# A change to a kernel

A Trainium2 kernel in Tile for eight cores. Each change is traced through the code before it is run; then its result is given, and at the end why.

## The inputs

From the reference program:

~~~python
kernel_name = 'mk_macaron_d1_jaxref_r4_8deaf8'
~~~

The reference program's inputs, by name, type and shape, before any split over the cores:

~~~text
L0_attn_h: bfloat16 [2, 2048, 256]
L0_attn_down_w: bfloat16 [64, 256]
L0_attn_up_w: bfloat16 [256, 64]
L0_attn_conv_w: bfloat16 [3, 64, 4]
L0_attn_conv_b: bfloat16 [3, 64]
L0_attn_Wr_w: bfloat16 [3, 64, 64]
L0_attn_Wr_b: bfloat16 [3, 64]
L0_attn_Wi_w: bfloat16 [3, 64, 64]
L0_attn_Wi_b: bfloat16 [3, 64]
L0_attn_log_a: bfloat16 [3, 64]
L0_attn_out_w: bfloat16 [3, 64, 64]
L0_attn_norm_w: bfloat16 [3, 64]
L0_ffn_Wr: bfloat16 [256, 8]
L0_ffn_br: bfloat16 [8]
L0_ffn_ln_g: bfloat16 [256]
L0_ffn_ln_b: bfloat16 [256]
L0_ffn_W1: bfloat16 [8, 256, 1024]
L0_ffn_b1: bfloat16 [8, 1024]
L0_ffn_W2: bfloat16 [8, 1024, 256]
L0_ffn_b2: bfloat16 [8, 256]
~~~

## The kernel

This version passes the check below. Lines that stand in the diff are not repeated here, as marked.

~~~python
# ... lines 1 to 5 stand in the diff
I32 = mybir.dt.int32
A = mybir.AluOpType
AF = mybir.ActivationFunctionType
AX = mybir.AxisListType
ET = mybir.EngineType
G8 = [list(range(8))]
NE, NL, CH, D, F, T = 8, 3, 64, 256, 1024, 512
def input_shard_spec():
    return {"L0_attn_h": (None, ("core_a", "core_b", "hbm"), None)}
def bc(ap, axis, n):
    u = ap.unsqueeze(axis)
    s = list(u.shape)
    s[axis] = n
    return u.to_broadcast(s)
def kernel(tc, ins, outs):
    nc = tc.nc
    out = outs[0]
    h_in = ins["L0_attn_h"]
    V, S, P, PE = nc.vector, nc.scalar, nc.gpsimd, nc.tensor
    I = {k.replace("L0_", ""): v[:] for k, v in ins.items()}
    import contextlib
    with contextlib.ExitStack() as stk:
        cp = stk.enter_context(tc.sbuf_pool(name="cp", bufs=1))
        wk = stk.enter_context(tc.sbuf_pool(name="wk", bufs=2))
        psz = stk.enter_context(tc.psum_pool(name="psz", bufs=3))
        psy = stk.enter_context(tc.psum_pool(name="psy", bufs=2))
        psm = stk.enter_context(tc.psum_pool(name="psm", bufs=3))
        def ct(shape, dt, name):
# ... lines 34 to 73 stand in the diff
        P.memset(ident[:], 0.0)
        P.affine_select(out=ident[:], in_=ident[:], compare_op=A.not_equal, fill=1.0, base=0,
                        pattern=[[-1, 128]], channel_multiplier=1)
        identh = ct([128, 128], F16, "identh")
        P.tensor_copy(identh[:], ident[:])
        tri = ct([128, 128], BF, "tri")
        P.memset(tri[:], 0.0)
        P.affine_select(out=tri[:], in_=tri[:], compare_op=A.is_ge, fill=1.0, base=0,
                        pattern=[[-1, 128]], channel_multiplier=1)
        onesbd = ct([128, 128], BF, "onesbd")
        P.memset(onesbd[:], 0.0)
        P.memset(onesbd[0:64, 0:64], 1.0 / 64)
        P.memset(onesbd[64:128, 64:128], 1.0 / 64)
        iot_i = ct([128, T], I32, "iot_i")
        P.iota(iot_i[:], [[1, T]], base=0, channel_multiplier=0)
        iot = ct([128, T], F16, "iot")
        P.tensor_copy(iot[:], iot_i[:])
        pio_i = ct([128, 4], I32, "pio_i")
        P.iota(pio_i[:], [[128, 4]], base=0, channel_multiplier=1)
        pio = ct([128, 4], F32, "pio")
        P.tensor_copy(pio[:], pio_i[:])
        io8_i = ct([128, NE], I32, "io8_i")
# ... lines 96 to 108 stand in the diff
                PE.transpose(dst_ps[o], i, ident[:n, :n])
        csum_ps = psm.tile([128, 512], F32, name="m")
        for k in range(2):
            PE.matmul(csum_ps[:, :NE], ones[:], wr_sb[:, k, :], start=(k == 0), stop=(k == 1))
        csum = ct([128, NE], F32, "csum")
        V.tensor_copy(csum[:], csum_ps[:, :NE])
        vt_ps = psm.tile([128, 1024], BF, name="m")
        PE.transpose(vt_ps[:, :84], vec[:], ident[:84, :84])
        vT = ct([128, 84], F32, "vT")
        V.tensor_copy(vT[:], vt_ps[:, :84])
        b1c = lambda e, t: vT[:, e * 8 + t:e * 8 + t + 1]
        b2c = lambda e, t: vT[:, 64 + e * 2 + t:64 + e * 2 + t + 1]
        gc = lambda t: vT[:, 80 + t:81 + t]
        bcl = lambda t: vT[:, 82 + t:83 + t]
        def attn_prep():
            dwT = ct([128, 2, CH], BF, "dwT")
            ps = psm.tile([128, 1024], BF, name="m")
            for k in range(2):
                PE.transpose(ps[:, k * CH:k * CH + CH], dwn[:, k * 128:k * 128 + 128], ident[:CH, :CH])
            P_eng = V
            P_eng.tensor_copy(dwT[:], ps[:, :128].rearrange("p (k c) -> p k c", k=2))
            upT = ct([128, D], BF, "upT")
            ps = psm.tile([128, 1024], BF, name="m")
            for k in range(2):
                PE.transpose(ps[:, k * 128:k * 128 + 128], upn[:, k].rearrange("p j c -> p (j c)"), ident[:])
            V.tensor_copy(upT[:], ps[:, :D])
            WT = ct([128, 3, NL, 128], BF, "WT")
            for q in range(3):
                ps = psm.tile([128, 1024], BF, name="m")
                for l in range(NL):
                    PE.transpose(ps[:, l * 128:l * 128 + 128], bdn[:, q, l, :], ident[:])
                V.tensor_copy(WT[:, q], ps[:, :NL * 128].rearrange("p (l c) -> p l c", l=NL))
            ps = psm.tile([128, 1024], BF, name="m")
            PE.transpose(ps[:, :15], avn[:].rearrange("r j c -> r (j c)"), ident[:15, :15])
            av = ct([128, 15], F32, "av")
            V.tensor_copy(av[:], ps[:, :15])
            cb_bf = ct([128, NL], BF, "cb_bf")
            V.tensor_copy(cb_bf[:], av[:, 0:3])
            fw = ct([128, 3, NL, 4, 128], BF, "fw")
            for l in range(NL):
                for q in range(2):
                    P.tensor_tensor(fw[:, q, l], bc(WT[:, q, l, :], 1, 4), bc(cw[:, l, :], 2, 128), op=A.mult)
                P.tensor_tensor(fw[:, 2, l], bc(ident[:], 1, 4), bc(cw[:, l, :], 2, 128), op=A.mult)
            ps = psm.tile([128, 512], F32, name="m")
            for l in range(NL):
                for q in range(2):
                    PE.matmul(ps[:, l * 2 + q:l * 2 + q + 1], WT[:, q, l, :], cb_bf[:, l:l + 1], start=True, stop=True)
            nb = ct([128, NL, 2], F32, "nb")
            V.tensor_tensor(nb[:], ps[:, :6].rearrange("p (l q) -> p l q", q=2),
                            av[:, 3:9].rearrange("p (q l) -> p l q", q=2), op=A.add)
            V.tensor_scalar(nb[:], nb[:], -1.0, None, op0=A.mult)
            la = av[:, 9:12]
            t = [ct([128, NL], F32, f"ls{i}") for i in range(6)]
            V.tensor_scalar(t[0][:], la, -1.0, None, op0=A.mult)
            V.tensor_tensor(t[0][:], t[0][:], la, op=A.min)
            S.activation(t[1][:], t[0][:], AF.Exp)
            V.tensor_scalar(t[2][:], t[1][:], 1.0, None, op0=A.add)
            S.activation(t[3][:], t[2][:], AF.Ln)
            V.tensor_scalar(t[2][:], t[2][:], -1.0, 1e-30, op0=A.add, op1=A.add)
            V.reciprocal(t[2][:], t[2][:])
            V.tensor_scalar(t[3][:], t[3][:], 1e-30, None, op0=A.add)
            V.tensor_tensor(t[3][:], t[3][:], t[2][:], op=A.mult)
# ... lines 171 to 178 stand in the diff
            for c in range(4):
                V.bn_stats(st[:, c, :], x[:, c, :])
# ... lines 181 to 214 stand in the diff
            V.tensor_tensor(key[:], lt_[:], bc(mx[:], 2, NE), op=A.is_ge)
            V.tensor_tensor(key[:], key[:], bc(io8[:], 1, 4), op=A.mult)
            km = ct([128, 4], F32, nm + "km")
            V.tensor_reduce(km[:], key[:], axis=AX.X, op=A.max)
            ol = ct([128, 4, 2, NE], BF, nm + "ol")
            V.tensor_tensor(ol[:, :, 0, :], key[:], bc(km[:], 2, NE), op=A.is_equal)
            V.tensor_tensor(ol[:, :, 1, :], bc(km[:], 2, NE), bc(io8[:], 1, 4), op=A.is_gt)
            cn_ps = psm.tile([128, 2 * NE], F32, name="m")
            for c in range(4):
                PE.matmul(cn_ps[:], ones[:], ol[:, c].rearrange("p a e -> p (a e)"), start=(c == 0), stop=(c == 3))
            ii = ct([1, 2 * NE], I32, nm + "ii")
            V.tensor_scalar(ii[:, :NE], cn_ps[0:1, :NE], 1.0, None, op0=A.max)
            V.tensor_copy(ii[:, NE:], cn_ps[0:1, NE:])
            pos_ps = psm.tile([128, 4, NE], F32, name="m")
            PE.matmul(pos_ps[:], tri[:], ol[:, :, 0, :], start=True, stop=False)
            for s in range(1, 4):
                PE.matmul(pos_ps[:, s:, :], ones[:], ol[:, :4 - s, 0, :], start=False, stop=False)
            for c in range(4):
                PE.matmul(pos_ps[:], ones[:], bc(ol[:, c, 1, :], 1, 4), start=False, stop=(c == 3))
            pm = ct([128, 4, NE], F32, nm + "pm")
# ... lines 235 to 248 stand in the diff
                    PE.matmul(ds_ps[:], xn[:, c, k * 128:k * 128 + 128], Pm[:, c, :], start=(c == 0), stop=(c == 3))
                if k == 0:
                    V.tensor_scalar(xsT[:, k, :512], ds_ps[:], gc(k), bcl(k), op0=A.mult, op1=A.add)
                else:
                    S.activation(xsT[:, k, :512], ds_ps[:], AF.Identity, bias=bcl(k), scale=gc(k))
            slh = ct([128, 4], F16, nm + "slh")
            V.tensor_copy(slh[:], slot[:])
            sb_ps = psm.tile([128, 512], F32, name="m")
            for c in range(4):
                PE.matmul(sb_ps[:, c * 128:c * 128 + 128], slh[:, c:c + 1].to_broadcast([128, 128]), identh[:], start=True, stop=True)
            sb = ct([128, T], F16, "f_sb")
            S.activation(sb[:], sb_ps[:], AF.Copy)
            PT = ct([128, 4, T], BF, "f_PT")
            for st in range(4):
                P.tensor_scalar(PT[:, st, :], sb[:], pio[:, st:st + 1], None, op0=A.is_equal)
            ge = ct([128, 4, NE], F32, nm + "ge")
            V.tensor_tensor(ge[:], lt_[:], bc(mx[:], 2, NE), op=A.subtract)
            S.activation(ge[:], ge[:], AF.Exp)
            gt = ct([128, 4], F32, nm + "gt")
            V.tensor_reduce(gt[:], ge[:], axis=AX.X, op=A.add)
            V.reciprocal(gt[:], gt[:])
            V.tensor_scalar(gt[:], gt[:], 0.5, None, op0=A.mult)
# ... lines 271 to 285 stand in the diff
            def up(e):
                for et, eng in engs.items():
                    eng.move_shape([shp(et, e)], [[(1, vals[et][e])]])
                hT = wk.tile([128, 8, 512], BF, name="hT")
                hts[e] = hT
                xs = wk.tile([128, 2, 512], BF, name="xs")
                V.tensor_copy(xs[:], xsT[:, :, bass.ds(vals[ET.DVE][NE + e], 512)])
                for t in range(8):
                    z = psz.tile([128, 512], F32, name="z")
                    for k in range(2):
                        PE.matmul(z[:].shape_from_register(shp(ET.PE, e)), w1[e][:, k, t * 128:t * 128 + 128],
                                  xs[:, k, :].shape_from_register(shp(ET.PE, e)),
                                  start=(k == 0), stop=(k == 1))
                    if t % 2 == 0:
                        V.tensor_scalar(hT[:, t, :].shape_from_register(shp(ET.DVE, e)),
                                        z[:].shape_from_register(shp(ET.DVE, e)), b1c(e, t), 0.0, op0=A.add, op1=A.max)
                    else:
                        S.activation(hT[:, t, :].shape_from_register(shp(ET.Activation, e)),
                                     z[:].shape_from_register(shp(ET.Activation, e)), AF.Relu, bias=b1c(e, t))
            def down(e):
                hT = hts[e]
                yw = yws[e % 2]
                for k in range(2):
                    y = psy.tile([128, 512], F32, name="y")
                    for t in range(8):
                        PE.matmul(y[:].shape_from_register(shp(ET.PE, e)), w2[e][:, t, k * 128:k * 128 + 128],
                                  hT[:, t, :].shape_from_register(shp(ET.PE, e)), start=(t == 0), stop=(t == 7))
                    if k == 0:
                        V.tensor_scalar(yw[:, k, :].shape_from_register(shp(ET.DVE, e)), y[:].shape_from_register(shp(ET.DVE, e)),
                                        b2c(e, k), None, op0=A.add)
                    else:
                        S.activation(yw[:, k, :].shape_from_register(shp(ET.Activation, e)), y[:].shape_from_register(shp(ET.Activation, e)),
                                     AF.Identity, bias=b2c(e, k))
                V.tensor_copy(ysT[:, :, bass.ds(vals[ET.DVE][NE + e], 512)], yw[:])
            for e in range(NE):
# ... lines 321 to 326 stand in the diff
            for st in range(4):
                for k in range(2):
                    PE.transpose(yt_ps[:, st * 256 + k * 128:st * 256 + k * 128 + 128], ysT[:, k, st * 128:st * 128 + 128], ident[:])
            V.tensor_copy(ys[:, 0:2], yt_ps[:, :512].rearrange("p (s d) -> p s d", s=2))
            S.activation(ys[:, 2:4], yt_ps[:, 512:].rearrange("p (s d) -> p s d", s=2), AF.Copy)
            for c in range(4):
# ... lines 333 to 349 stand in the diff
                PE.transpose(xl_ps[:, k * 512 + c * 128:k * 512 + c * 128 + 128], xl[:, c, k * 128:k * 128 + 128], ident[:])
# ... lines 351 to 438 stand in the diff
~~~

## The check

Each version is built for the chip and then run in the instruction-level simulator with its race detector on. The run must end, and the outputs must be finite and agree with the reference within bounds. A version can fail by a data race, a semaphore race, a deadlock, NaN or inf, wrong values, a read of memory that it has not written, or a refusal by the build. The simulator fills memory that was never written with NaN and refuses most reads of bytes that still belong to an earlier tile. Tile gives a tile its slot at its first write; tiles of one tag take their slots in the order in which the code first writes them, while other ready work may be reordered; a deadlock over slots is found when the kernel is built.

## Change 1, to the kernel above

~~~diff
--- before.py
+++ after.py
@@ -1,5 +1,7 @@
 from concourse import mybir
 import concourse.bass as bass
+from concourse.libnrt import PhysicalAddress, get_dma_mask_from_physical, logical_to_physical_core_id
+NOSYNC = mybir.DependencyInfo(mybir.DependencyClass.NoSync, mybir.DependencyReason.DATA)
 BF = mybir.dt.bfloat16
 F16 = mybir.dt.float16
 F32 = mybir.dt.float32
@@ -34,40 +36,44 @@
             return cp.tile(shape, dt, name=name)
         S.preload_act_table_set("natural_log_exp_and_others")
         pid = nc.vector.partition_id()
+        ld = nc.sync.dma_start
         x_in = ct([128, 4, D], BF, "x_in")
-        nc.sync.dma_start(out=x_in[:], in_=h_in.rearrange("b (c p) d -> p (b c) d", p=128))
+        ld(out=x_in[:], in_=h_in.rearrange("b (c p) d -> p (b c) d", p=128))
         wr_sb = ct([128, 2, NE], BF, "wr_sb")
-        nc.scalar.dma_start(out=wr_sb[:], in_=I["ffn_Wr"].rearrange("(k p) e -> p k e", p=128))
+        ld(out=wr_sb[:], in_=I["ffn_Wr"].rearrange("(k p) e -> p k e", p=128))
         br_sb = ct([128, NE], BF, "br_sb")
-        nc.scalar.dma_start(out=br_sb[:], in_=I["ffn_br"].partition_broadcast(128))
+        ld(out=br_sb[:], in_=I["ffn_br"].partition_broadcast(128))
         vec = ct([84, 128], BF, "vec")
-        nc.scalar.dma_start(out=vec[0:64, :], in_=I["ffn_b1"].rearrange("e (t p) -> (e t) p", p=128))
-        nc.scalar.dma_start(out=vec[64:80, :], in_=I["ffn_b2"].rearrange("e (t p) -> (e t) p", p=128))
-        nc.scalar.dma_start(out=vec[80:82, :], in_=I["ffn_ln_g"].rearrange("(t p) -> t p", p=128))
-        nc.scalar.dma_start(out=vec[82:84, :], in_=I["ffn_ln_b"].rearrange("(t p) -> t p", p=128))
+        ld(out=vec[0:64, :], in_=I["ffn_b1"].rearrange("e (t p) -> (e t) p", p=128))
+        ld(out=vec[64:80, :], in_=I["ffn_b2"].rearrange("e (t p) -> (e t) p", p=128))
+        ld(out=vec[80:82, :], in_=I["ffn_ln_g"].rearrange("(t p) -> t p", p=128))
+        ld(out=vec[82:84, :], in_=I["ffn_ln_b"].rearrange("(t p) -> t p", p=128))
         w1 = [ct([128, 2, F], BF, f"w1_{e}") for e in range(NE)]
         w2 = [ct([128, 8, D], BF, f"w2_{e}") for e in range(NE)]
-        for e in range(NE):
-            nc.sync.dma_start(out=w1[e][:], in_=I["ffn_W1"][e].rearrange("(k p) f -> p k f", p=128))
-            nc.sync.dma_start(out=w2[e][:], in_=I["ffn_W2"][e].rearrange("(k p) d -> p k d", p=128))
+        def ld_expert(e):
+            ld(out=w1[e][:], in_=I["ffn_W1"][e].rearrange("(k p) f -> p k f", p=128))
+            ld(out=w2[e][:], in_=I["ffn_W2"][e].rearrange("(k p) d -> p k d", p=128))
+        for e in range(4):
+            ld_expert(e)
         dwn = ct([CH, D], BF, "dwn")
-        nc.scalar.dma_start(out=dwn[:], in_=I["attn_down_w"])
+        ld(out=dwn[:], in_=I["attn_down_w"])
         upn = ct([128, 2, 2, CH], BF, "upn")
         for j in range(2):
-            nc.scalar.dma_start(out=upn[:, :, j, :], in_=I["attn_up_w"].rearrange("(k p) c -> p k c", p=128))
+            ld(out=upn[:, :, j, :], in_=I["attn_up_w"].rearrange("(k p) c -> p k c", p=128))
         bdn = ct([128, 3, NL, 128], BF, "bdn")
         P.memset(bdn[:], 0.0)
         for q, nm in enumerate(("attn_Wr_w", "attn_Wi_w", "attn_out_w")):
             for j in range(2):
-                nc.scalar.dma_start(out=bdn[64 * j:64 * j + 64, q, :, 64 * j:64 * j + 64],
-                                    in_=I[nm].rearrange("l o i -> o l i"))
+                ld(out=bdn[64 * j:64 * j + 64, q, :, 64 * j:64 * j + 64], in_=I[nm].rearrange("l o i -> o l i"))
         cw = ct([128, NL, 4], BF, "cw")
         for j in range(2):
-            nc.scalar.dma_start(out=cw[64 * j:64 * j + 64], in_=I["attn_conv_w"].rearrange("l c k -> c l k"))
+            ld(out=cw[64 * j:64 * j + 64], in_=I["attn_conv_w"].rearrange("l c k -> c l k"))
         avn = ct([15, 2, CH], BF, "avn")
         for q, nm in enumerate(("attn_conv_b", "attn_Wr_b", "attn_Wi_b", "attn_log_a", "attn_norm_w")):
             for j in range(2):
-                nc.scalar.dma_start(out=avn[3 * q:3 * q + 3, j, :], in_=I[nm])
+                ld(out=avn[3 * q:3 * q + 3, j, :], in_=I[nm])
+        for e in range(4, NE):
+            ld_expert(e)
         ones = ct([128, 128], BF, "ones")
         P.memset(ones[:], 1.0)
         ident = ct([128, 128], BF, "ident")
@@ -96,13 +102,22 @@
         P.iota(io8_i[:], [[-1, NE]], base=8, channel_multiplier=0)
         io8 = ct([128, NE], F32, "io8")
         P.tensor_copy(io8[:], io8_i[:])
-        cst = ct([128, 4], F32, "cst")
-        P.memset(cst[:, 0:1], 1e-5)
-        P.memset(cst[:, 1:2], 1e-10)
-        P.memset(cst[:, 2:3], 1e-6)
-        P.memset(cst[:, 3:4], 1.0)
         zer = ct([128, 256], F32, "zer")
         P.memset(zer[:], 0.0)
+        g0 = ct([128, 9, 3], BF, "g0")
+        P.memset(g0[:, 0, :], 0.0)
+        gs = [ct([128, 9, 6], F32, f"g{l}") for l in range(NL)]
+        Sxs = [ct([128, 10], F32, f"Sx{l}") for l in range(NL)]
+        for l in range(NL):
+            P.memset(gs[l][:, 0, :], 0.0)
+            P.memset(Sxs[l][:, 0:2], 0.0)
+        xsT = ct([128, 2, 1024], BF, "f_xsT")
+        P.memset(xsT[:, :, 512:], 0.0)
+        ysT = ct([128, 2, 1024], BF, "f_ysT")
+        yws = [ct([128, 2, 512], BF, f"f_yw{j}") for j in range(2)]
+        for j in range(2):
+            P.memset(yws[j][:], 0.0)
+        ev = [ct([128, 8, D], BF, f"ev{c}") for c in range(4)]
         def transposes(dst_ps, srcs):
             for o, i in srcs:
                 n = i.shape[0]
@@ -171,8 +186,21 @@
             V.tensor_tensor(t[3][:], t[3][:], t[1][:], op=A.mult)
             V.tensor_scalar(t[4][:], la, 0.0, None, op0=A.min)
             V.tensor_tensor(t[4][:], t[4][:], t[3][:], op=A.subtract)
-            V.tensor_scalar(t[5][:], t[4][:], 8.0, None, op0=A.mult)
-            return dict(dwT=dwT, upT=upT, WT=WT, fw=fw, nb=nb, ca=t[5], cb=av[:, 0:3], nw=av[:, 12:15])
+            V.tensor_scalar(t[5][:], t[4][:], -8.0, 1e-19, op0=A.mult, op1=A.max)
+            S.activation(t[5][:], t[5][:], AF.Ln)
+            uw_ps = psm.tile([128, 512], F32, name="m")
+            for k in range(2):
+                PE.matmul(uw_ps[:, :NE], upn[:, k].rearrange("p j c -> p (j c)"), wr_sb[:, k, :], start=(k == 0), stop=(k == 1))
+            for k in range(2):
+                PE.matmul(uw_ps[:, NE:NE + 1], upn[:, k].rearrange("p j c -> p (j c)"), ones[:, 0:1], start=(k == 0), stop=(k == 1))
+            usum = ct([128, 1], F32, "usum")
+            V.tensor_scalar(usum[:], uw_ps[:, NE:NE + 1], 1.0 / D, None, op0=A.mult)
+            UW = ct([128, NE + 1], BF, "UW")
+            ucs = ct([128, NE], F32, "ucs")
+            V.tensor_scalar(ucs[:], csum[:], usum[:, 0:1], None, op0=A.mult)
+            V.tensor_tensor(UW[:, :NE], uw_ps[:, :NE], ucs[:], op=A.subtract)
+            V.tensor_copy(UW[:, NE:], usum[:])
+            return dict(dwT=dwT, upT=upT, WT=WT, fw=fw, nb=nb, lca=t[5], cb=av[:, 0:3], nw=av[:, 12:15], UW=UW)
         def ln_stats(x, nm):
             st = ct([128, 4, 6], F32, nm + "st")
             mv = ct([128, 4, 2], F32, nm + "mv")
@@ -181,34 +209,14 @@
             for c in range(4):
                 V.bn_aggr(mv[:, c, :], st[:, c, :])
             return mv
-        def rstd_of(mv, nm, scale, bias_ap):
+        def rstd_of(var, nm, scale, bias, pw=-0.5):
             r = ct([128, 4], F32, nm)
-            S.activation(r[:], mv[:, :, 1], AF.Ln, bias=bias_ap, scale=scale)
-            S.activation(r[:], r[:], AF.Exp, scale=-0.5)
+            S.activation(r[:], var, AF.Ln, bias=bias, scale=scale)
+            S.activation(r[:], r[:], AF.Exp, scale=pw)
             return r
         reg_reason = "token counts and their prefix sums, at most 512 by construction"
-        def ffn(x, xb, n, res_dtype, out_tile, final_cb):
+        def ffn(n, lt_, xn, r2, x, outs_, mid_cb, final_cb):
             nm = f"f{n}_"
-            xt_ps = psm.tile([128, 1024], BF, name="m")
-            for k in range(2):
-                for c in range(4):
-                    PE.transpose(xt_ps[:, k * 512 + c * 128:k * 512 + c * 128 + 128], xb[:, c, k * 128:k * 128 + 128], ident[:])
-            xT = ct([128, 2, T], BF, "f_xT")
-            S.activation(xT[:, 0], xt_ps[:, :512], AF.Copy)
-            S.activation(xT[:, 1], xt_ps[:, 512:], AF.Copy)
-            mv = ln_stats(x, nm)
-            r1 = rstd_of(mv, nm + "r1", 1.0, cst[:, 0:1])
-            r2 = rstd_of(mv, nm + "r2", 1.0 + 1e-5, cst[:, 1:2])
-            lg_ps = psm.tile([128, 4, NE], F32, name="m")
-            for c in range(4):
-                for k in range(2):
-                    PE.matmul(lg_ps[:, c, :], xT[:, k, c * 128:c * 128 + 128], wr_sb[:, k, :], start=(k == 0), stop=(k == 1))
-            lt_ = ct([128, 4, NE], F32, nm + "l")
-            tmp = ct([128, 4, NE], F32, nm + "tmp")
-            V.tensor_tensor(tmp[:], bc(csum[:], 1, 4), bc(mv[:, :, 0], 2, NE), op=A.mult)
-            V.tensor_tensor(tmp[:], lg_ps[:], tmp[:], op=A.subtract)
-            V.tensor_tensor(tmp[:], tmp[:], bc(r1[:], 2, NE), op=A.mult)
-            V.tensor_tensor(lt_[:], tmp[:], bc(br_sb[:], 1, 4), op=A.add)
             mx = ct([128, 4], F32, nm + "mx")
             V.tensor_reduce(mx[:], lt_[:], axis=AX.X, op=A.max)
             key = ct([128, 4, NE], F32, nm + "key")
@@ -235,14 +243,9 @@
             V.tensor_tensor(pm[:], pos_ps[:], ol[:, :, 0, :], op=A.mult)
             slot = ct([128, 4], F32, nm + "slot")
             V.tensor_reduce(slot[:], pm[:], axis=AX.X, op=A.add)
-            xn = ct([128, 4, D], BF, "f_xn")
-            for c in range(4):
-                V.tensor_scalar(xn[:, c, :], x[:, c, :], mv[:, c, 0:1], r2[:, c:c + 1], op0=A.subtract, op1=A.mult)
             Pm = ct([128, 4, T], BF, "f_P")
             for c in range(4):
-                V.tensor_scalar(Pm[:, c, :], iot[:], slot[:, c:c + 1], None, op0=A.is_equal)
-            xsT = ct([128, 2, 1024], BF, "f_xsT")
-            P.memset(xsT[:, :, 512:], 0.0)
+                lastP = V.tensor_scalar(Pm[:, c, :], iot[:], slot[:, c:c + 1], r2[:, c:c + 1], op0=A.is_equal, op1=A.mult)
             for k in range(2):
                 ds_ps = psz.tile([128, 512], F32, name="z")
                 for c in range(4):
@@ -271,15 +274,14 @@
             engs = {ET.PE: PE, ET.Activation: S, ET.DVE: V}
             vals = {}
             for et, eng in engs.items():
-                _, vv = nc.values_load_multi_w_load_instructions(
+                li, vv = nc.values_load_multi_w_load_instructions(
                     ii[0:1, :], engines=[et], min_val=0, max_val=512,
                     skip_runtime_bounds_check_because=reg_reason)
                 vals[et] = vv
-            ysT = ct([128, 2, 1024], BF, "f_ysT")
+                if et == ET.DVE:
+                    for q in li:
+                        tc.add_manual_dep(getattr(q, "ins", q), lastP.ins.name, NOSYNC, reason="P first")
             hts = {}
-            yws = [ct([128, 2, 512], BF, f"f_yw{j}") for j in range(2)]
-            for j in range(2):
-                P.memset(yws[j][:], 0.0)
             def shp(et, e):
                 r = engs[et].shape_register(n * NE + e)
                 return r
@@ -321,6 +323,8 @@
                 up(e)
                 if e > 0:
                     down(e - 1)
+                if e == 4 and mid_cb is not None:
+                    mid_cb()
             down(NE - 1)
             ys = ct([128, 4, D], BF, "f_ys")
             yt_ps = psm.tile([128, 1024], BF, name="m")
@@ -333,17 +337,55 @@
                 cb_ps = psy.tile([128, 512], F32, name="y")
                 for st in range(4):
                     PE.matmul(cb_ps[:, :D], PT[:, st, c * 128:c * 128 + 128], ys[:, st, :], start=(st == 0), stop=(st == 3))
-                V.scalar_tensor_tensor(out_tile[:, c, :], cb_ps[:, :D], gt[:, c:c + 1], x[:, c, :], op0=A.mult, op1=A.add)
+                V.scalar_tensor_tensor(outs_[c], cb_ps[:, :D], gt[:, c:c + 1], x[:, c, :], op0=A.mult, op1=A.add)
                 if final_cb is not None:
                     final_cb(c)
+        def logits(raw_minus_mean, r1, nm):
+            l_ = ct([128, 4, NE], F32, nm + "l")
+            V.tensor_tensor(l_[:], raw_minus_mean[:], bc(r1[:], 2, NE), op=A.mult)
+            V.tensor_tensor(l_[:], l_[:], bc(br_sb[:], 1, 4), op=A.add)
+            return l_
+        xt_ps = psm.tile([128, 1024], BF, name="m")
+        for k in range(2):
+            for c in range(4):
+                PE.transpose(xt_ps[:, k * 512 + c * 128:k * 512 + c * 128 + 128], x_in[:, c, k * 128:k * 128 + 128], ident[:])
+        xT = ct([128, 2, T], BF, "f_xT")
+        S.activation(xT[:, 0], xt_ps[:, :512], AF.Copy)
+        S.activation(xT[:, 1], xt_ps[:, 512:], AF.Copy)
+        mv = ln_stats(x_in, "f0_")
+        r1 = rstd_of(mv[:, :, 1], "f0_r1", 1.0, 1e-5)
+        r2 = rstd_of(mv[:, :, 1], "f0_r2", 1.0 + 1e-5, 1e-10)
+        lg_ps = psm.tile([128, 4, NE], F32, name="m")
+        for c in range(4):
+            for k in range(2):
+                PE.matmul(lg_ps[:, c, :], xT[:, k, c * 128:c * 128 + 128], wr_sb[:, k, :], start=(k == 0), stop=(k == 1))
+        tmp = ct([128, 4, NE], F32, "f0_tmp")
+        V.tensor_tensor(tmp[:], bc(csum[:], 1, 4), bc(mv[:, :, 0], 2, NE), op=A.mult)
+        V.tensor_tensor(tmp[:], lg_ps[:], tmp[:], op=A.subtract)
+        xn = ct([128, 4, D], BF, "f_xn")
+        nmn = ct([128, 4], F32, "f0_nm")
+        V.tensor_scalar(nmn[:], mv[:, :, 0], -1.0, None, op0=A.mult)
+        for c in range(4):
+            S.activation(xn[:, c, :], x_in[:, c, :], AF.Identity, bias=nmn[:, c:c + 1])
         x1 = ct([128, 4, D], F32, "x1")
-        ffn(x_in, x_in, 0, F32, x1, None)
-        W = attn_prep()
-        mv = ln_stats(x1, "a")
-        ra = rstd_of(mv, "ra", 1.0, cst[:, 0:1])
+        W = {}
+        sta = ct([128, 4, 6], F32, "ast")
+        mva = ct([128, 4, 2], F32, "amv")
+        def x1_done(c):
+            V.bn_stats(sta[:, c, :], x1[:, c, :])
+        ffn(0, logits(tmp, r1, "f0_"), xn, r2, x_in, [x1[:, c, :] for c in range(4)],
+            lambda: W.update(attn_prep()), x1_done)
+        for c in range(4):
+            V.bn_aggr(mva[:, c, :], sta[:, c, :])
+        ra = rstd_of(mva[:, :, 1], "ra", 1.0, 1e-5)
+        nma = ct([128, 4], F32, "nma")
+        V.scalar_tensor_tensor(nma[:], mva[:, :, 0], -1.0, ra[:], op0=A.mult, op1=A.mult)
         xl = ct([128, 4, D], BF, "xl")
         for c in range(4):
-            V.tensor_scalar(xl[:, c, :], x1[:, c, :], mv[:, c, 0:1], ra[:, c:c + 1], op0=A.subtract, op1=A.mult)
+            if c % 2 == 0:
+                V.tensor_scalar(xl[:, c, :], x1[:, c, :], mva[:, c, 0:1], ra[:, c:c + 1], op0=A.subtract, op1=A.mult)
+            else:
+                S.activation(xl[:, c, :], x1[:, c, :], AF.Identity, bias=nma[:, c:c + 1], scale=ra[:, c:c + 1])
         xl_ps = psm.tile([128, 1024], BF, name="m")
         for k in range(2):
             for c in range(4):
@@ -351,88 +393,133 @@
         xlT = ct([128, 2, T], BF, "xlT")
         S.activation(xlT[:, 0], xl_ps[:, :512], AF.Copy)
         V.tensor_copy(xlT[:, 1], xl_ps[:, 512:])
-        x0_ps = psm.tile([128, 512], F32, name="m")
+        x0_ps = psy.tile([128, 512], F32, name="y")
         for b in range(2):
             for k in range(2):
                 PE.matmul(x0_ps[64 * b:64 * b + 64, :256], W["dwT"][:, k, :], xlT[:, k, b * 256:b * 256 + 256], start=(k == 0), stop=(k == 1))
         X = wk.tile([128, 259], BF, name="X")
-        g0 = ct([128, 9, 3], BF, "g0")
-        P.memset(g0[:, 0, :], 0.0)
         V.tensor_copy(X[:, 3:259], x0_ps[:, :256])
         with tc.collective(replica_groups=G8, shared_outs=[g0[:, 1:9, :]], sems=1) as cc:
             (recv,) = cc.sems
             inc = cc.remote_dma_broadcast_einops(g0[:, 1:9, :], X[:, 256:259], remote_sem=recv, repeat="R p f -> S p R f")
             cc.wait_inc(recv, inc, acquire=[g0[:, 1:9, :]])
         V.tensor_copy(X[:, 0:3], g0[:, bass.ds(pid, 1), :].squeeze(1))
+        sda = rstd_of(mva[:, :, 1], "sda", 1.0, 1e-5, 0.5)
+        lb_ps = psm.tile([128, 4, NE], F32, name="m")
+        for c in range(4):
+            for k in range(2):
+                PE.matmul(lb_ps[:, c, :], xlT[:, k, c * 128:c * 128 + 128], wr_sb[:, k, :], start=(k == 0), stop=(k == 1))
+        lbase = ct([128, 4, NE], F32, "lbase")
+        V.tensor_tensor(lbase[:], lb_ps[:], bc(sda[:], 2, NE), op=A.mult)
         for l in range(NL):
-            zz = psz.tile([128, 512], F32, name="z")
-            for q in range(2):
+            zr = psz.tile([128, 512], F32, name="z")
+            zi = psz.tile([128, 512], F32, name="z")
+            zc = psz.tile([128, 512], F32, name="z")
+            for q, z in ((0, zr), (1, zi), (2, zc)):
                 for k in range(4):
-                    PE.matmul(zz[:, q * 256:q * 256 + 256], W["fw"][:, q, l, k, :], X[:, k:k + 256], start=(k == 0), stop=(k == 3))
-            xc = psz.tile([128, 512], F32, name="z")
-            for k in range(4):
-                PE.matmul(xc[:, :256], W["fw"][:, 2, l, k, :], X[:, k:k + 256], start=(k == 0), stop=(k == 3))
-            ee = wk.tile([128, 512], F32, name="ee")
-            for q in range(2):
-                S.activation(ee[:, q * 256:q * 256 + 256], zz[:, q * 256:q * 256 + 256], AF.Exp, bias=W["nb"][:, l, q:q + 1], scale=-1.0)
-            V.tensor_scalar(ee[:], ee[:], 1e19, None, op0=A.min)
-            S.activation(ee[:], ee[:], AF.Ln, bias=cst[:, 3:4])
-            r = wk.tile([128, 256], F32, name="r")
-            S.activation(r[:], ee[:, :256], AF.Exp, scale=-1.0)
+                    PE.matmul(z[:, :256], W["fw"][:, q, l, k, :], X[:, k:k + 256], start=(k == 0), stop=(k == 3))
+            er = wk.tile([128, 256], F32, name="er")
+            ei = wk.tile([128, 256], F32, name="ei")
+            S.activation(er[:], zr[:, :256], AF.Exp, bias=W["nb"][:, l, 0:1], scale=-1.0)
+            V.tensor_scalar(er[:], er[:], 1e19, None, op0=A.min)
+            S.activation(ei[:], zi[:, :256], AF.Exp, bias=W["nb"][:, l, 1:2], scale=-1.0)
+            V.tensor_scalar(ei[:], ei[:], 1e19, None, op0=A.min)
+            S.activation(er[:], er[:], AF.Ln, bias=1.0)
+            u = wk.tile([128, 256], F32, name="u")
+            S.activation(u[:], er[:], AF.Exp, scale=-1.0, bias=W["lca"][:, l:l + 1])
+            q_ = wk.tile([128, 256], F32, name="q_")
+            S.activation(q_[:], u[:], AF.Exp, scale=-2.0)
+            V.tensor_scalar(q_[:], q_[:], -1.0, -1e-19, op0=A.add, op1=A.min)
             a = wk.tile([128, 256], F32, name="a")
-            S.activation(a[:], r[:], AF.Exp, scale=W["ca"][:, l:l + 1])
-            q_ = wk.tile([128, 256], F32, name="q_")
-            V.scalar_tensor_tensor(q_[:], a[:], -1.0, a[:], op0=A.mult, op1=A.mult)
-            V.tensor_scalar(q_[:], q_[:], 1.0, 1e-30, op0=A.add, op1=A.max)
-            S.activation(q_[:], q_[:], AF.Ln)
-            HA = wk.tile([128, 2, 256], F32, name="HA")
-            V.tensor_tensor_scan(HA[:, 1, :], a[:], zer[:], 1.0, op0=A.mult, op1=A.add)
-            V.scalar_tensor_tensor(q_[:], q_[:], 0.5, ee[:, 256:], op0=A.mult, op1=A.subtract)
-            S.activation(q_[:], q_[:], AF.Exp)
-            V.scalar_tensor_tensor(q_[:], xc[:, :256], W["cb"][:, l:l + 1], q_[:], op0=A.add, op1=A.mult)
-            V.tensor_tensor_scan(HA[:, 0, :], a[:], q_[:], 0.0, op0=A.mult, op1=A.add)
-            snd = wk.tile([128, 6], F32, name="snd")
-            V.tensor_copy(snd[:].rearrange("p (a f) -> p a f", a=2), HA[:, :, 253:256])
-            g = wk.tile([128, 9, 6], F32, name=f"g{l}")
-            P.memset(g[:, 0, :], 0.0)
+            S.activation(a[:], u[:], AF.Exp, scale=-1.0)
+            S.activation(ei[:], ei[:], AF.Ln, bias=1.0)
+            S.activation(ei[:], ei[:], AF.Exp, scale=-1.0)
+            S.activation(q_[:], q_[:], AF.Ln, scale=-1.0)
+            S.activation(q_[:], q_[:], AF.Exp, scale=0.5)
+            Ac = wk.tile([128, 256], F32, name="Ac")
+            HA = wk.tile([128, 259], F32, name="HA")
+            V.tensor_tensor_scan(Ac[:], a[:], zer[:], 1.0, op0=A.mult, op1=A.add)
+            V.tensor_copy(HA[:, 256:259], Ac[:, 253:256])
+            Ab = wk.tile([128, 256], BF, name="Ab")
+            P.tensor_copy(Ab[:], Ac[:])
+            ix = wk.tile([128, 256], F32, name="ix")
+            V.scalar_tensor_tensor(ix[:], zc[:, :256], W["cb"][:, l:l + 1], ei[:], op0=A.add, op1=A.mult)
+            V.tensor_tensor(ix[:], ix[:], q_[:], op=A.mult)
+            V.tensor_tensor_scan(HA[:, 0:256], a[:], ix[:], 0.0, op0=A.mult, op1=A.add)
+            g, Sx = gs[l], Sxs[l]
             with tc.collective(replica_groups=G8, shared_outs=[g[:, 1:9, :]], sems=1) as cc:
                 (recv,) = cc.sems
-                inc = cc.remote_dma_broadcast_einops(g[:, 1:9, :], snd[:], remote_sem=recv, repeat="R p f -> S p R f")
+                inc = cc.remote_dma_broadcast_einops(g[:, 1:9, :], HA[:, 253:259], remote_sem=recv, repeat="R p f -> S p R f")
                 cc.wait_inc(recv, inc, acquire=[g[:, 1:9, :]])
-            Sx = wk.tile([128, 10], F32, name="Sx")
-            P.memset(Sx[:, 0:2], 0.0)
+            Hb = wk.tile([128, 256], BF, name="Hb")
+            S.activation(Hb[:], HA[:, 0:256], AF.Copy)
+            wo = W["WT"][:, 2, l, :]
+            y = psy.tile([128, 512], F32, name="y")
+            PE.matmul(y[:, 3:259], wo, Hb[:], start=True, stop=False)
             V.tensor_tensor_scan(Sx[:, 2:10], g[:, 1:9, 5], g[:, 1:9, 2], 0.0, op0=A.mult, op1=A.add)
-            HB = wk.tile([128, 259], BF, name="HB")
             gk = g[:, bass.ds(pid, 1), :].squeeze(1)
-            V.scalar_tensor_tensor(HB[:, 0:3], gk[:, 3:6], Sx[:, bass.ds(pid, 1)], gk[:, 0:3], op0=A.mult, op1=A.add)
-            V.scalar_tensor_tensor(HB[:, 3:259], HA[:, 1, :], Sx[:, bass.ds(pid + 1, 1)], HA[:, 0, :], op0=A.mult, op1=A.add)
-            y = psy.tile([128, 512], F32, name="y")
-            PE.matmul(y[:, :259], W["WT"][:, 2, l, :], HB[:], start=True, stop=True)
+            woc = wk.tile([128, 128], BF, name="woc")
+            V.tensor_scalar(woc[:], wo, Sx[:, bass.ds(pid + 1, 1)], None, op0=A.mult)
+            Hh = wk.tile([128, 3], BF, name="Hh")
+            V.scalar_tensor_tensor(Hh[:], gk[:, 3:6], Sx[:, bass.ds(pid, 1)], gk[:, 0:3], op0=A.mult, op1=A.add)
+            PE.matmul(y[:, 3:259], woc[:], Ab[:], start=False, stop=True)
+            PE.matmul(y[:, 0:3], wo, Hh[:], start=True, stop=True)
             sq = wk.tile([128, 259], BF, name="sq")
-            S.activation(sq[:], y[:, :259], AF.Square)
             ss = psy.tile([128, 512], F32, name="y")
-            PE.matmul(ss[:, :259], onesbd[:], sq[:], start=True, stop=True)
             rs = wk.tile([128, 259], F32, name="rs")
-            S.activation(rs[:], ss[:, :259], AF.Ln, bias=cst[:, 2:3])
-            S.activation(rs[:], rs[:], AF.Exp, scale=-0.5)
             X = wk.tile([128, 259], BF, name="X")
-            V.scalar_tensor_tensor(X[:], y[:, :259], W["nw"][:, l:l + 1], rs[:], op0=A.mult, op1=A.mult)
+            hv = ((131, 259), (0, 131))
+            for lo, hi in hv:
+                S.activation(sq[:, lo:hi], y[:, lo:hi], AF.Square)
+                PE.matmul(ss[:, lo:hi], onesbd[:], sq[:, lo:hi], start=True, stop=True)
+            for lo, hi in hv:
+                S.activation(rs[:, lo:hi], ss[:, lo:hi], AF.Ln, bias=1e-6)
+                S.activation(rs[:, lo:hi], rs[:, lo:hi], AF.Exp, scale=-0.5)
+                V.scalar_tensor_tensor(X[:, lo:hi], y[:, lo:hi], W["nw"][:, l:l + 1], rs[:, lo:hi], op0=A.mult, op1=A.mult)
         x2 = ct([128, 4, D], F32, "x2")
-        x2b = ct([128, 4, D], BF, "x2b")
+        lg2 = psm.tile([128, 4, NE + 1], F32, name="m")
         for c in range(4):
             b, hf = divmod(c, 2)
-            en = psy.tile([128, 512], F32, name="y")
-            PE.matmul(en[:, :D], X[64 * b:64 * b + 64, 3 + hf * 128:3 + hf * 128 + 128], W["upT"][64 * b:64 * b + 64, :], start=True, stop=True)
-            V.tensor_tensor(x2[:, c, :], en[:, :D], x1[:, c, :], op=A.add)
-            S.activation(x2b[:, c, :], x2[:, c, :], AF.Copy)
-        xo = ct([128, 4, D], BF, "xo")
-        ev = ct([128, 4, 8, D], BF, "ev")
-        def final(c):
+            PE.matmul(lg2[:, c, :], X[64 * b:64 * b + 64, 3 + hf * 128:3 + hf * 128 + 128], W["UW"][64 * b:64 * b + 64, :], start=True, stop=True)
+        m2n = ct([128, 4], F32, "m2n")
+        V.scalar_tensor_tensor(m2n[:], lg2[:, :, NE], -1.0, mva[:, :, 0], op0=A.mult, op1=A.subtract)
+        xn2 = ct([128, 4, D], BF, "xn2")
+        vs = ct([128, 4], F32, "vs")
+        sj = ct([128, D], BF, "sj")
+        ens = [psy.tile([128, 512], F32, name="y") for _ in range(2)]
+        for c in range(4):
             b, hf = divmod(c, 2)
-            with tc.collective(replica_groups=G8, shared_outs=[ev[:, c]], sems=1) as cc:
-                (recv,) = cc.sems
-                inc = cc.remote_dma_broadcast_einops(ev[:, c], xo[:, c, :], remote_sem=recv, repeat="R p f -> S p R f")
-                cc.wait_inc(recv, inc, acquire=[ev[:, c]])
+            en = ens[b][:, hf * 256:hf * 256 + 256]
+            PE.matmul(en, X[64 * b:64 * b + 64, 3 + hf * 128:3 + hf * 128 + 128], W["upT"][64 * b:64 * b + 64, :], start=True, stop=True)
+            V.scalar_tensor_tensor(x2[:, c, :], en, m2n[:, c:c + 1], x1[:, c, :], op0=A.add, op1=A.add)
+            S.activation(sj[:], x2[:, c, :], AF.Square, accum_out=vs[:, c:c + 1])
+            P.tensor_copy(xn2[:, c, :], x2[:, c, :])
+        r1 = rstd_of(vs[:], "f1_r1", 1.0 / D, 1e-5)
+        r2 = rstd_of(vs[:], "f1_r2", (1.0 + 1e-5) / D, 1e-10)
+        tmp2 = ct([128, 4, NE], F32, "f1_tmp")
+        V.tensor_tensor(tmp2[:], lg2[:, :, :NE], lbase[:], op=A.add)
+        def residual():
+            for c in range(4):
+                P.tensor_scalar(x2[:, c, :], x2[:, c, :], m2n[:, c:c + 1], None, op0=A.subtract)
+        ffn(1, logits(tmp2, r1, "f1_"), xn2, r2, x2, [ev[c][:, 0, :] for c in range(4)], residual, None)
+        with tc.collective(replica_groups=G8, shared_outs=[t[:, 1:8, :] for t in ev], sems=4) as cc:
+            for arm in tc.SwitchCoreId([ET.Pool], n=128):
+                rank = arm.logical % 8
+                if rank == 0:
+                    total = 0
+                    for r in range(1, 8):
+                        src = logical_to_physical_core_id(arm.logical + r, 0)
+                        total += bin(get_dma_mask_from_physical(src, int(arm))).count("1")
+                    cc.wait_entry_barrier(synchronizes=[])
+                    for c in range(4):
+                        cc.wait_inc(cc.sems[c], total, acquire=[ev[c][:, 1:8, :]])
+                else:
+                    dst = PhysicalAddress.from_phys(logical_to_physical_core_id(arm.logical - rank, 0), node_id=0)
+                    mask = get_dma_mask_from_physical(int(arm), dst.phys)
+                    for c in range(4):
+                        cc.remote_dma(ev[c][:, rank, :], ev[c][:, 0, :], remote_sem=cc.sems[c],
+                                      pid=dst.pnc, routing_id=dst.rid, dma_engine_mask=mask)
+        for c in range(4):
+            b, hf = divmod(c, 2)
             eng = nc.sync if c % 2 == 0 else nc.scalar
-            eng.dma_start(out=out[b].rearrange("(r h p) d -> h p r d", h=2, p=128)[hf], in_=ev[:, c])
-        ffn(x2, x2b, 1, BF, xo, final)
+            eng.dma_start(out=out[b].rearrange("(r h p) d -> h p r d", h=2, p=128)[hf], in_=ev[c][:])
~~~

### Trace

**Step 1. Inventory, in diff order.**
- Imports: physical-core helpers and a NoSync `DependencyInfo`.
- Loads: all through `nc.sync`; experts 0–3 before the attention weights, 4–7 after.
- `cst` goes. `g0`, `gs`, `Sxs`, `xsT`, `ysT`, `yws` and `ev` are created early with memsets.
- `attn_prep`: returns `lca` (a log) and adds `uw_ps` (tag "m") and `UW` [128, 9].
- `rstd_of`: takes a variance, an immediate bias and a power.
- `ffn`: gets `lt_`, `xn`, `r2` from outside; `Pm` is scaled by `r2`; a manual dependency on `lastP`; `mid_cb` at e == 4.
- Attention loop: three "z" tiles, `Ac`/`HA`/`Ab`/`Hb`, split matmuls into `y`, halves of `sq`/`ss`/`rs`/`X`.
- After the loop: `lg2` (tag "m"), `ens` (two "y" tiles), `m2n`, `xn2`.
- Output: one collective with 4 semaphores that gathers to rank 0, then the output DMAs.

**Step 2. Loads and early buffers.** `bdn` has `P.memset(bdn[:], 0.0)` before its block DMAs, in one tile, so Tile orders them. `xsT[:, :, 512:]` is zeroed once; later writes go only to `xsT[:, k, :512]`. Expert windows start at most at 512, so they end at 1024, within the tile. `ysT` is read only in columns 0:512, and expert 0 writes `ds(0, 512)`. In the second `ffn`, `yws` holds finite results of the first. These reads have writers.

**Step 3. `cst` removed.** Could a reader remain? The visible users now pass the immediates `1e-5`, `1e-10`, `bias=1.0` and `bias=1e-6`. The Trainium skill's ScalarE page allows immediate scale and bias.

**Step 4. `attn_prep` in the middle of `ffn`.** At e == 4, `W.update(attn_prep())` runs after `down(3)`. Its "m" tiles are each copied out before the third successor needs the slot. In `uw_ps` columns 0:8 finish their k = 0, 1 group before column 8 starts; the second start clears bits, not data. `V.tensor_tensor(UW[:, :NE], uw_ps..., ucs...)` has one PSUM input. Closed.

**Step 5. Decay arithmetic.** `t[5]` becomes ln(max(-8·t4, 1e-19)). Then `u` = exp(lca − ln(1+e)), `a` = exp(−u), and `q_` = exp(−2u) − 1, capped at −1e-19, so `AF.Ln, scale=-1.0` sees a positive number. The root of 1 − a² follows. This agrees with the former formula and stays finite.

**Step 6. The `y` bank.** `y[:, 3:259]` starts with `wo`·`Hb`, then `woc`·`Ab` with `start=False`, then `y[:, 0:3]` with `start=True`. Does the last start spoil the accumulation? It comes after the second matmul, and same-bank TensorE pairs keep queue order; matmuls on TensorE start and complete in program order. All three use 128 contraction rows, so no row tiles differ. The sum survives. `Ab`·(`wo` scaled per row by the carry) is the old `HB` term.

**Step 7. Normalization identities.** `Pm` holds one-hot times `r2`, and `xn` is only centred, so their product equals the old one. For the second `ffn`, `UW` is up·Wr minus mean(up)·csum, and `lbase` is (x1 − mean)·Wr, since `sda` undoes `ra`. `x2` is centred by `m2n`, and `residual` subtracts `m2n` to restore it before the output. Values agree.

**Step 8. `lg2`.** The tile is one [128, 4, 9] fp32, 144 bytes per partition, one bank. The loop writes:
`PE.matmul(lg2[:, c, :], X[64 * b:64 * b + 64, ...], W["UW"][64 * b:64 * b + 64, :], ...)`.
- c = 0: b = 0, operands on partitions 0–63, row tile 0, columns 0:9.
- c = 1: b = 0, row tile 0, columns 9:18.
- c = 2: b = 1, operands on partitions 64–127, row tile 64, columns 18:27.
- c = 3: row tile 64, columns 27:36.

Each output covers all 128 partitions, so c = 1 and c = 2 write the same bank and all four quadrants from different row tiles. Does anything separate them? Both are TensorE, so no semaphore is made between them. The Trainium skill's PSUM page says different row tiles may not access one bank at the same time, that software must synchronize them, and that such writes raised a collision at four or more fp32 columns per matmul. Here there are nine. Disjoint columns do not help, because the conflict is by bank and quadrant. In-order start and completion does not help either, since matmuls on different row groups overlap, starting about 4 ns apart.

**Step 9. Did the old code have the same pattern?** It wrote `en = psy.tile(...)` per c: with two slots, c = 1 and c = 2 fell in different banks, and c = 2 reused the slot of c = 0 only after the vector read. `x0_ps` splits by output partition, with 128 contraction rows, so those are column tiles. The pattern in `lg2` is new.

**Step 10. `ens`.** `ens[b]` gives each row tile its own bank. Halves c = 0 and c = 1 share a bank and a row tile; the vector read and the next PE write are serialized by bank. This part is sound.

**Step 11. Final gather.** Rank 0 waits per semaphore for the summed mask counts, then its DMA reads `ev[c]`. On ranks 1–7 slots 1:8 of `ev[c]` have no printed writer, yet `in_=ev[c][:]` reads them. Whether those cores' outputs or reads count is not shown by the printed lines. This is a second suspicion, and it comes later in the run.

**Step 12. Weighing.** The `lg2` collision is met first: adjacent matmuls from row tiles 0 and 64 into one bank with nothing between. The unwritten `ev` slots on ranks 1–7 come after it and depend on what is inspected. Remaining doubt is whether the detector judges two TensorE writes. The forecast is a PSUM bank conflict at `lg2`.

Verdict before the run: it fails with a data race (chance of passing: 36 in 100).

### Result

The version failed with a data race.

~~~text
concourse.bass_interp.WorkerRaceCondition: Worker process crashed during simulation: 1 (exit code 1), 2 (exit code 1), 3 (exit code 1), 4 (exit code 1), 5 (exit code 1), 7 (exit code 1), 8 (exit code 1)
Worker 1 raised bass_rust.PsumBankConflict: PSUM bank conflict (core 0): PE WRITE(m_1383) and the earlier PE WRITE(m_1383) both use PSUM bank 7, partitions 0-31, and nothing orders them: the earlier instruction is PE instruction #840 and engine PE is only synchronized with PE instructions through #836. PSUM collision: two Tensor Engine matmuls from different row tiles (stationary operands at SBUF partitions 0 and 64, tiling mode 64x128) write the same PSUM bank quadrant (partitions 0-127 and 0-127) without ordering. The PE array runs different row tiles of one tiling mode concurrently; on trn2 [cut]
Prior Instruction I-1385 :  PE Matmult out=[dt.float32@m_1383_set+9:[[36, 128], [1, 9]]] in=[dt.bfloat16@UW_852_set:[[9, 64], [1, 9]], dt.bfloat16@X_1371_set+131:[[259, 64], [1, 128]]] start_tensor_calc=True stop_tensor_calc=True tile_size=(64, 128) tile_position=(0, 0) ldweights=False  layer=timed_kernel
Current Instruction I-1386 :  PE Matmult out=[dt.float32@m_1383_set+18:[[36, 128], [1, 9]]] in=[dt.bfloat16@UW_852_set+576:[[9, 64], [1, 9]], dt.bfloat16@X_1371_set+16579:[[259, 64], [1, 128]]] start_tensor_calc=True stop_tensor_calc=True tile_size=(64, 128) tile_position=(64, 0) ldweights=False  layer=timed_kernel
Prior Instruction Traceback:
File "kernel.py", line 483, in kernel
PE.matmul(lg2[:, c, :], X[64 * b:64 * b + 64, 3 + hf * 128:3 + hf * 128 + 128], W["UW"][64 * b:64 * b + 64, :], start=True, stop=True)
~~~

## Trying a fix

Step 8 found this. `m_1383` is `lg2` in bank 7: I-1385 writes offset 9 (c = 1, row 0), I-1386 offset 18 (c = 2, row 64). The repair gives each row tile its own bank, as `ens` does. The message is cut after "on trn2".

~~~diff
--- before.py
+++ after.py
@@ -478,10 +478,11 @@
                 V.scalar_tensor_tensor(X[:, lo:hi], y[:, lo:hi], W["nw"][:, l:l + 1], rs[:, lo:hi], op0=A.mult, op1=A.mult)
         x2 = ct([128, 4, D], F32, "x2")
-        lg2 = psm.tile([128, 4, NE + 1], F32, name="m")
+        lg2 = [psm.tile([128, 2, NE + 1], F32, name="m") for _ in range(2)]
         for c in range(4):
             b, hf = divmod(c, 2)
-            PE.matmul(lg2[:, c, :], X[64 * b:64 * b + 64, 3 + hf * 128:3 + hf * 128 + 128], W["UW"][64 * b:64 * b + 64, :], start=True, stop=True)
+            PE.matmul(lg2[b][:, hf, :], X[64 * b:64 * b + 64, 3 + hf * 128:3 + hf * 128 + 128], W["UW"][64 * b:64 * b + 64, :], start=True, stop=True)
         m2n = ct([128, 4], F32, "m2n")
-        V.scalar_tensor_tensor(m2n[:], lg2[:, :, NE], -1.0, mva[:, :, 0], op0=A.mult, op1=A.subtract)
+        for b in range(2):
+            V.scalar_tensor_tensor(m2n[:, 2 * b:2 * b + 2], lg2[b][:, :, NE], -1.0, mva[:, 2 * b:2 * b + 2, 0], op0=A.mult, op1=A.subtract)
         xn2 = ct([128, 4, D], BF, "xn2")
         vs = ct([128, 4], F32, "vs")
@@ -498,5 +499,6 @@
         r2 = rstd_of(vs[:], "f1_r2", (1.0 + 1e-5) / D, 1e-10)
         tmp2 = ct([128, 4, NE], F32, "f1_tmp")
-        V.tensor_tensor(tmp2[:], lg2[:, :, :NE], lbase[:], op=A.add)
+        for b in range(2):
+            V.tensor_tensor(tmp2[:, 2 * b:2 * b + 2, :], lg2[b][:, :, :NE], lbase[:, 2 * b:2 * b + 2, :], op=A.add)
         def residual():
             for c in range(4):
~~~

Row tiles 0 and 64 now write two live tiles, which never share a bank. Tag "m" has three slots; `lg2` takes two, and both are read into `m2n` and `tmp2` before the second `ffn` needs more than the third, so no slot deadlock should arise. The PSUM total stays at eight banks. The main risk is hidden behind the first fault: ranks 1 to 7 read slots 1:8 of `ev` unwritten, which matters if their outputs or reads count. Chance of passing: 66 in 100.

The patched version read memory that it had not written, or went out of bounds.

~~~text
concourse.bass_interp.WorkerFailure: Worker process crashed during simulation: 3 (exit code 1), 6 (exit code 1), 7 (exit code 1), 8 (exit code 1)
Worker 3 raised RuntimeError: Attempt to read data for sbuf tensor ev0_235 (id: 54) accessed memory that's partially uninitialized
(The other workers' errors are in this exception's `raised`, and on stderr.)
~~~

### A second try, on top of the first

The first fault is gone: the run reports no bank conflict, and step 11's second suspicion now shows. The message says that `ev0_235`, the tile `ev[0]`, is read while partially uninitialized. Its local writer is `outs_[c]`, slot 0 alone. In the gather, only `dst` built from `arm.logical - rank` receives slots 1:8, so ranks 1 to 7 have no writer for them; yet every core runs the DMA with `in_=ev[c][:]` after the arms. `wait_inc` there supplies counts, not bytes. The gather together with this unconditional read is the fault. Each core that stores `out` needs all eight slots. A memset would silence the read but on ranks 1 to 7 store zeros as results. The broadcast delivers real data, and needs a source outside its destination: `xo`. All four tiles are mended.

~~~diff
--- before.py
+++ after.py
@@ -504,22 +504,11 @@
             for c in range(4):
                 P.tensor_scalar(x2[:, c, :], x2[:, c, :], m2n[:, c:c + 1], None, op0=A.subtract)
-        ffn(1, logits(tmp2, r1, "f1_"), xn2, r2, x2, [ev[c][:, 0, :] for c in range(4)], residual, None)
-        with tc.collective(replica_groups=G8, shared_outs=[t[:, 1:8, :] for t in ev], sems=4) as cc:
-            for arm in tc.SwitchCoreId([ET.Pool], n=128):
-                rank = arm.logical % 8
-                if rank == 0:
-                    total = 0
-                    for r in range(1, 8):
-                        src = logical_to_physical_core_id(arm.logical + r, 0)
-                        total += bin(get_dma_mask_from_physical(src, int(arm))).count("1")
-                    cc.wait_entry_barrier(synchronizes=[])
-                    for c in range(4):
-                        cc.wait_inc(cc.sems[c], total, acquire=[ev[c][:, 1:8, :]])
-                else:
-                    dst = PhysicalAddress.from_phys(logical_to_physical_core_id(arm.logical - rank, 0), node_id=0)
-                    mask = get_dma_mask_from_physical(int(arm), dst.phys)
-                    for c in range(4):
-                        cc.remote_dma(ev[c][:, rank, :], ev[c][:, 0, :], remote_sem=cc.sems[c],
-                                      pid=dst.pnc, routing_id=dst.rid, dma_engine_mask=mask)
+        xo = ct([128, 4, D], BF, "xo")
+        ffn(1, logits(tmp2, r1, "f1_"), xn2, r2, x2, [xo[:, c, :] for c in range(4)], residual, None)
+        for c in range(4):
+            with tc.collective(replica_groups=G8, shared_outs=[ev[c][:]], sems=1) as cc:
+                (recv,) = cc.sems
+                inc = cc.remote_dma_broadcast_einops(ev[c][:], xo[:, c, :], remote_sem=recv, repeat="R p f -> S p R f")
+                cc.wait_inc(recv, inc, acquire=[ev[c][:]])
         for c in range(4):
             b, hf = divmod(c, 2)
~~~

Each of the eight cores pushes its `xo` chunk into its own slot of every `ev[c]`, and the output DMA waits for the announced count, so every slot has a writer. The starting kernel passed with this form of collective. `xo` adds 2 KiB per partition. The early loads, both row-tile banks and the reworked attention stay. What remains is an arithmetic slip in the new identities that no run has yet compared with the reference. Chance of passing: 86 in 100.

The patched version passed the check.

The run confirms that both faults are gone and that the outputs agree with the reference; the patched version was not run on a chip. Separate banks cure the collision, and the broadcast gives every slot of `ev` a real writer. One sentence of the second try is wrong: `wait_inc` supplies no counts. It stands only in the rank 0 arm and declares a count; on the other ranks the join after the arms pads the semaphore up to that count, so the later read does not hang there, though no byte has come. The patch gives up the gather to rank 0 and its single collective with four semaphores; the physical-core imports are left unused. No run tested the broadcast alone.

## Why change 1 failed

Two rules decide the case. The PSUM page of the Trainium skill says that different row tiles may not write one bank quadrant at the same time, disjoint columns included, and that software must order them; Tile leaves two TensorE writes to queue order alone. Before the change, each `en` had its own "y" tile, and a slot was written again only after the vector read. A chip would be harmed too: that page gives error 1004 at four or more fp32 columns per matmul, and here there are nine.

The second rule is that a declared count on a receive semaphore writes no bytes: a buffer read on every core needs its bytes written on every core. Before the change, the broadcast into `ev[:, c]` did that.

The trace in hindsight. Step 8 decided the first run. The recount holds: 4 × 9 × 4 = 144 bytes, columns 9:18 and 18:27.

Step 1 errs in one detail that decided nothing: it lists `ysT` and `ev` among the buffers created with memsets, but the change gives neither one a memset, as Step 11 relies on for `ev`.

Step 12's doubt, whether the detector judges two TensorE writes, is settled: it does when they come from different row tiles of one tiling mode. Its order of the two faults also held. Step 11's second suspicion was not reached in the first run and was confirmed by the second, once the bank conflict was gone. Step 11 left open whether reads on ranks 1–7 count: the simulator refused such a read. Whether those ranks' outputs are compared with the reference is not shown by the runs printed here. The patched version fills all eight slots on every rank, so it does not depend on the answer.

To carry over. When a change packs several matmul outputs into one PSUM tile, check the start partitions of their SBUF operands: with fewer than 128 contraction rows, outputs from different row tiles of one tiling mode that fall in one bank quadrant need separate banks, a wait or an explicit drain, even at disjoint columns. When a broadcast becomes a gather to one core, check what the other cores still read.
